# A change to a kernel

A Trainium2 kernel in raw Bass for eight cores. Each change is traced through the code before it is run; then its result is given, and at the end why.

## The kernel

This version passes the check below. Parts that the changes do not touch are left out, as marked.

~~~python
from contextlib import ExitStack
import concourse.bass as bass
from concourse import mybir
F32 = mybir.dt.float32
F32R = mybir.dt.float32r
ALU = mybir.AluOpType
ACT = mybir.ActivationFunctionType
AX = mybir.AxisListType
CORES = 8
P = 128
B, C, HW = 4, 256, 4096
W_IMG = 64
KT = C // P
CH = 512
NC = HW // CH
NP = B * NC
# ... lines 17 to 19 left out
NT = NC * B // CORES
D = C // 8
DV = C // 2
W1 = 2 * D + DV
# ... lines 24 to 31 left out
BN_EPS = 1e-5
EXP_LN_SET = 6
# ... lines 34 to 46 stand in the diff
WEIGHT_X_STEP = PROJECTIONS[PROJECTIONS.index(("tp", NC - 1)) + 1]
BANKS_P = 4
# ... lines 49 to 51 left out
    return next((m for m in range(1, NT) if shift_step(m) == s), None)
W_GH, W_GL = 0, KT * DV
W_TA = W_GL + KT * DV
W_SET = W_TA + KT * P
# ... lines 56 to 67 stand in the diff
        def sem(name):
            return ctx.enter_context(nc.semaphore(name))
        with nc.sbuf_tensor("xl", [P, NC, 2, KT, CH], F32) as xl_t:
# ... lines 71 to 73 left out
            pass
        xs_t = sb("xs", [P, NC, 2, KT, CH], F32R)
# ... lines 76 to 111 stand in the diff
              nc.sbuf_tensor("xT", [P, XTR, TL, XW], F32R) as xT_t):
            pass
        theta4 = sb("theta4", [P, NT, CH], F32R)
# ... lines 115 to 120 left out
        y_t = sb("y", [P, NT, 2, CH], F32R)
# ... lines 122 to 125 left out
        psum = ctx.enter_context(nc.psum_tensor("psum", [P, 8, 512], F32))
# ... lines 127 to 131 left out
            return psum[:, B_STEP] if m == 0 else psum[:, B_STEP + 1]
        xin = [sem(f"xin{i}") for i in range(XRING)]
# ... lines 134 to 148 stand in the diff
        w1_hi, w1_lo = sem("w1_hi"), sem("w1_lo")
        wy_mm, wy_hi, wy_lo = sem("wy_mm"), sem("wy_hi"), sem("wy_lo")
        vt_high, vt_parts = sem("vt_high"), sem("vt_parts")
        vx_mm, vx_hi, vx_lo = sem("vx_mm"), sem("vx_hi"), sem("vx_lo")
        xadd_in = [sem(f"xadd_in{i}") for i in range(2)]
        w_mm, w_sum, w_hi, w_lo = sem("w_mm"), sem("w_sum"), sem("w_hi"), sem("w_lo")
# ... lines 155 to 161 stand in the diff
        one_rows = sem("one_rows")
        g_mm, g_raw, g_bias = sem("g_mm"), sem("g_raw"), sem("g_bias")
        gt_mm, gt_hi, gt_lo = sem("gt_mm"), sem("gt_hi"), sem("gt_lo")
        e1_mm, mx, ex1, ln_done = sem("e1_mm"), sem("mx"), sem("ex1"), sem("ln_done")
        sh_all, sh_hi, sh_two = sem("sh_all"), sem("sh_hi"), sem("sh_two")
        sh_mm, sh_row = sem("sh_mm"), sem("sh_row")
        e2_mm, ex2, pt_hi, pt_lo = sem("e2_mm"), sem("ex2"), sem("pt_hi"), sem("pt_lo")
        pv_mm, o_hi, o_lo = sem("pv_mm"), sem("o_hi"), sem("o_lo")
        y_mm, y_ev, stored = sem("y_mm"), sem("y_ev"), [sem(f"stored{m}") for m in range(KT)]
# ... lines 171 to 183 left out
        def xs(p):
            return xs_t[:, p]
        def xl(p):
            return xl_t[:, p, 1]
        def smc(off, n=1, parts=P):
            return sm[0:parts, off:off + n]
# ... lines 190 to 193 left out
        def tp_bank(p):
            return bank("tp", p)
# ... lines 196 to 201 left out
        def y_bank(t, m):
            return m if t == NT - 1 else B_Y
        def pooled(ap):
# ... lines 205 to 217 stand in the diff
            for n in range(NP):
                b, c = divmod(n, NC)
# ... lines 220 to 226 left out
                if 0 <= n - EARLY_CONSTS_FROM < len(early_consts):
                    sp.dma_start(*early_consts[n - EARLY_CONSTS_FROM]).then_inc(consts, 16)
                if 0 <= n - LATE_CONSTS_FROM < len(late_consts):
                    sp.dma_start(*late_consts[n - LATE_CONSTS_FROM]).then_inc(consts_late, 16)
# ... lines 231 to 233 left out
            for m in range(NT):
                sp.wait_ge(th_hi, m + 1)
                sp.dma_start(theta4[2 * D:3 * D, m].bitcast(F32), theta4[0:D, m].bitcast(F32)).then_inc(th4[m], 16)
# ... lines 237 to 246 left out
            for m in range(KT):
                sp.wait_ge(stored[m], 16 * NT)
        @block.gpsimd
# ... lines 250 to 269 stand in the diff
                part = slice(p * PCH, (p + 1) * PCH)
                pool.wait_ge(phi_hi, p + 1)
                nc.gpsimd.tensor_scalar(phi4[0:D, part], phib[D:2 * D, p % 2], 1.0, 1.0, ALU.mult, ALU.mult).then_inc(phi_two, 1)
                pool.wait_ge(phi_two, p + 1)
                nc.gpsimd.tensor_tensor(phi4[2 * D:3 * D, part], phib[D:2 * D, p % 2], phi4[D:2 * D, part], ALU.subtract).then_inc(phi_lo, 1)
# ... lines 275 to 277 left out
            def probs_hi(s):
# ... lines 279 to 281 left out
                nc.gpsimd.tensor_scalar(pT[:, s % PRING, 0], expT[:, s % PRING], 1.0, 1.0, ALU.mult, ALU.mult).then_inc(pt_hi, 1)
# ... lines 283 to 285 left out
        def _(act):
            def gram_out(b):
                act.wait_ge(gram_mm, NC * (b + 1))
                if b >= 2:
                    act.wait_ge(mid_ev, DVE_RESULTS * (b - 2) + 1)
                for m in range(KT):
# ... lines 292 to 308 stand in the diff
            for n in range(NP):
                if n == 0:
                    for h in range(2):
                        act.wait_ge(xin_first[h], 16)
                        nc.scalar.copy(xT_hi(0)[:, half(h)], xt_in[:, 0, half(h)]).then_inc(tr_hi, 1)
                    continue
                act.wait_ge(xin[n % XRING], chunk_in(n))
                if n >= XTR:
                    act.wait_ge(gram_mm, n - XTR + 1)
# ... lines 318 to 360 stand in the diff
            def weight_g_hi():
                act.wait_ge(w_sum, 2)
# ... lines 363 to 369 stand in the diff
                if p == 0:
                    act.wait_ge(bias_ev, 1)
                nc.scalar.activation(theta4[0:D, p], psum[0:D, tp_bank(p)], ACT.Identity, bias=smc(S_BT, 1, D)).then_inc(th_hi, 1)
# ... lines 373 to 454 left out
        def _(pe):
            def split_product(o, wh, wl, vh, vl, start, stop):
                nc.tensor.matmul(o, wh, vh, start=start, stop=False)
                nc.tensor.matmul(o, wl, vh, start=False, stop=False)
                return nc.tensor.matmul(o, wh, vl, start=False, stop=stop)
            def gram(n):
# ... lines 461 to 463 left out
                else:
                    pe.wait_ge(ones_set, 1)
                if c == 0 and b >= 2:
                    pe.wait_ge(gram_ev, b - 1)
                for t in range(TL):
# ... lines 469 to 473 left out
                    nc.tensor.matmul(gram_bank(b, GRAM_C)[:, 0:SYMW], own[:, 0:P], own[:, 0:SYMW], start=first, stop=last)
                    nc.tensor.matmul(gram_bank(b, GRAM_A)[:, 0:SYMW], low[:, 0:P], own[:, 0:SYMW], start=first, stop=False)
# ... lines 476 to 600 stand in the diff
                for m in range(KT):
                    for k in range(KT):
                        ins = nc.tensor.matmul(psum[:, at, m * W1 + cols.start:m * W1 + cols.stop], a_s[:, k, m * P:(m + 1) * P],
                                               sw1_s[:, k, cols], start=(k == 0), stop=(k == KT - 1))
                ins.then_inc(w_mm, 1)
# ... lines 606 to 622 stand in the diff
                    pe.wait_ge(wy_lo, 1)
# ... lines 624 to 630 stand in the diff
                for k in range(KT):
                    w = wk(W_TA, P)[:, k]
                    ins = split_product(psum[0:2 * D, tp_bank(p)], w[:, 0:2 * D], w[:, 2 * D:4 * D], x_p[:, 0, k], x_p[:, 1, k],
                                        k == 0, k == KT - 1)
                ins.then_inc(th_mm, 1)
# ... lines 636 to 643 stand in the diff
                                        k == 0, k == KT - 1)
                ins.then_inc(g_mm, 1)
            def turn_g(p):
                pe.wait_ge(g_bias, p + 1)
                nc.tensor.transpose(psum[:, g_bank(p), 0:P], gpool[:, p % GPRING], ident[:]).then_inc(gt_mm, 1)
# ... lines 649 to 773 left out
        def _(dve):
            tt, ts, stt, cp = nc.vector.tensor_tensor, nc.vector.tensor_scalar, nc.vector.scalar_tensor_tensor, nc.vector.tensor_copy
            steps = [0]
            def then(ins):
                steps[0] += 1
                ins.then_inc(chain, 1)
                dve.wait_ge(chain, steps[0])
            def gram_sum(b):
                dve.wait_ge(gram_hl, b + 1)
                s, low = s1[:, b % 2], hl[:, b % 2]
# ... lines 784 to 827 stand in the diff
            for n in range(NP):
                b, c = divmod(n, NC)
                if n == 0:
                    for h in range(2):
                        dve.wait_ge(tr_hi, h + 1)
                        tt(xT_lo(0)[:, half(h)], xt_in[:, 0, half(h)], xT_hi(0)[:, half(h)], ALU.subtract).then_inc(tr_lo, 1)
                    continue
                dve.wait_ge(tr_hi, n + 2)
                tt(xT_lo(n), xt_in[:, n % XRING], xT_hi(n), ALU.subtract).then_inc(tr_lo, 1)
# ... lines 837 to 884 stand in the diff
            then(stt(h, r, -0.5, r, ALU.mult, ALU.mult))
            then(tt(h, h, v, ALU.mult))
            then(stt(r, h, 1.5, smc(S_RG, KT), ALU.add, ALU.mult))
            for cols in (slice(DV, W1), slice(0, DV)):
# ... lines 889 to 906 stand in the diff
                tt(w32[:, :, cols], o[:, :, cols], w1T_s[:, :, cols], ALU.add).then_inc(w_sum, 1)
            def weight_tp_lo():
                dve.wait_ge(w_hi, 1)
                tt(wk(W_TA, P)[:, :, 2 * D:4 * D], w32[:, :, DV:W1], wk(W_TA, P)[:, :, 0:2 * D], ALU.subtract).then_inc(w_lo, 1)
            def weight_g_lo():
# ... lines 912 to 918 stand in the diff
            def weight_x_lo():
                dve.wait_ge(wx_hi, 1)
                tt(wxl[:], psum[:, 2, 0:C], wxh[:], ALU.subtract).then_inc(wx_lo, 1)
            def y_out(t, m):
# ... lines 923 to 926 left out
                stt(ostage[:, m], psum[:, y_bank(t, m)], smc(S_FB + m), xadd[:, t % 2, m], ALU.add, ALU.add).then_inc(y_ev, 1)
            def theta_lo(p):
                dve.wait_ge(th_hi, p + 1)
                stt(theta4[D:2 * D, p], psum[0:D, tp_bank(p)], smc(S_BT, 1, D), theta4[0:D, p], ALU.add, ALU.subtract).then_inc(th_lo, 1)
# ... lines 931 to 1008 left out
def kernel(**inputs):
# ... lines 1010 to 1012 left out
    def a(name):
        return np.asarray(inputs[name])
    def tiles(w):
        return np.ascontiguousarray(w.reshape(KT, P, -1).transpose(1, 0, 2))
# ... lines 1017 to 1020 left out
    btp = np.zeros((P, 1), f)
# ... lines 1022 to 1029 stand in the diff
        "w1T": tiles(np.concatenate([a("L1_conv_g_w"), a("L1_conv_theta_w"), a("L1_conv_phi_w")]).T),
        "woT": np.ascontiguousarray(a("L1_conv_out_w").T),
# ... lines 1032 to 1041 left out
    for core in range(CORES):
# ... lines 1043 to 1056 left out
~~~

## The check

Each version is built for the chip and then run in the instruction-level simulator with its race detector on. The run must end, and the outputs must be finite and agree with the reference within bounds. A version can fail by a data race, a semaphore race, a deadlock, NaN or inf, wrong values, a read of memory that it has not written, or a refusal by the build. The simulator fills memory that was never written with NaN and refuses most reads of bytes that still belong to an earlier tile.

## Change 1, to the kernel above

~~~diff
--- before.py
+++ after.py
@@ -34,13 +34,12 @@
 XRING = 8
 XTR = 6
 X_LOADS = {20: 0, 22: 1, 24: 2, 26: 3, 27: 4, 28: 5, 30: 6, 31: 7}
-X_SPLITS = {19: 0, 23: 1, 27: 2, 30: 3}
+X_SPLITS = {19: (0,), 21: (1,), 23: (2,), 27: (3,), 29: (4,), 30: (5,), 31: (6, 7)}
 EARLY_CONSTS_FROM, LATE_CONSTS_FROM = 2, 16
-Q_CHUNK = 8
-FIRST_STAGE, STAGE_STEP = 1, 2
-OWN_A_CHUNK = 2 * NC + FIRST_STAGE + 3 * STAGE_STEP
+FIRST_STAGE, STAGE_STEP = 1, 1
 LEAD = 2
-DVE_X_SPLITS = 4
+OWN_Y_EARLY = {30: 0, 31: 1}
+LATE_SPLITS = 24
 GPRING = 4
 PROJECTED = "ttttttttgggggggg"
 PROJECTIONS = [("tp" if kind == "t" else "g", PROJECTED[:i].count(kind)) for i, kind in enumerate(PROJECTED)]
@@ -56,12 +55,17 @@
 XW = 2 * C + 2
 SYMW = C + 2
 GRAM_A, GRAM_B, GRAM_C = 0, 1, 2
-S_M, S_VAR, S_RT, S_S, S_H, S_CW, S_D, S_FB, S_GB, S_BT, S_BG, S_ONE, S_YV, S_RG, S_V, S_EPS, S_W = \
-    0, 8, 10, 12, 14, 16, 20, 22, 24, 26, 27, 28, 29, 31, 33, 35, 36
+S_VAR, S_RT, S_S, S_H, S_CW, S_D, S_FB, S_GB, S_BT, S_BG, S_RG, S_V, S_EPS, S_W = \
+    0, 2, 4, 6, 8, 12, 14, 16, 18, 19, 20, 22, 24, 26
 V_WB, V_GAM, V_BETA, V_BO, V_BTP, V_BG, V_G, V_BP, V_W = 0, 2, 4, 6, 8, 9, 10, 11, 12
-SYM, TEE, VEE, GRAM_VEE, COV, STAGES = 0, 1, 2, 3, 4, 5
+SYM, TEE, KAY, ZEE, COV, STAGES = 0, 1, 2, 3, 4, 5
 DVE_RESULTS = STAGES - 1
-def nonlocal_then_attention(nc, xT_in, x, wp, wgT, wtb, wwT, ww, w1T, woT, bgB, cols, eye, out):
+SIGNS = (1.0, 1.0, 1.0, -1.0, 1.0, -1.0 / B)
+NX = len(SIGNS)
+U_W = 2 * B + 1
+COV_W = U_W + DV
+ALL_W = COV_W + U_W + 2
+def nonlocal_then_attention(nc, xT_in, x, wpT, wgtT, wtb, wwT, ww, w1T, woT, bgB, cols, eye, out):
     with ExitStack() as ctx:
         def sb(name, shape, dt=F32):
             return ctx.enter_context(nc.sbuf_tensor(name, shape, dt))
@@ -76,36 +80,28 @@
         wset = sb("wset", [P, W_SET], F32R)
         woh, wol = sb("woh", [P, C], F32R), sb("wol", [P, C], F32R)
         ident = sb("ident", [P, P])
-        zero_bp, zero_m = sb("zero_bp", [P, P]), sb("zero_m", [P, KT, P])
-        zero_q, zero_r = sb("zero_q", [P, KT, P]), sb("zero_r", [P, P])
         sm = sb("sm", [P, S_W])
         vc = sb("vc", [P, V_W])
-        one = sb("one", [P, 1])
-        wp_s, wgT_s = sb("wp", [P, C]), sb("wgT", [P, KT, DV])
+        wpT_s, wgtT_s = sb("wpT", [P, KT, DV]), sb("wgtT", [P, KT, C])
         wtb_s, wwT_s = sb("wtb", [P, C + 1]), sb("wwT", [P, C])
-        ww_s, w1T_s = sb("ww", [P, KT, DV]), sb("w1T", [P, KT, W1])
+        ww_s, w1T_s = sb("ww", [P, KT, DV + U_W]), sb("w1T", [P, KT, W1])
         wo_s, bgB_s = sb("wo", [P, C]), sb("bgB", [P, DV])
-        q_s, r_s = sb("q", [P, KT, C]), sb("r", [P, C + 1])
+        r_s = sb("r", [P, KT, DV + NX])
         s1 = sb("s1", [P, 2, KT, SYMW])
         hl = sb("hl", [P, 2, KT, SYMW])
         e_s, t1_s = sb("e", [P, KT, C]), sb("t1", [P, KT, DV])
-        vt_s, evt_s = sb("vt", [P, KT, DV]), sb("evt", [P, KT, DV])
-        gb_s = sb("gb", [P, DV])
-        vc_row, vc_own = sb("vc_row", [P, DV]), sb("vc_own", [P, DV])
-        vm_row, vm_neg = sb("vm_row", [P, DV]), sb("vm_neg", [P, DV])
-        y_own, dev_row = sb("y_own", [P, DV]), sb("dev_row", [P, DV])
-        dev_sum, dev_mean = sb("dev_sum", [P, DV]), sb("dev_mean", [P, DV])
-        y_mean = sb("y_mean", [P, DV])
-        cov = sb("cov", [P, DV])
+        gb_s, k_s = sb("gb", [P, DV]), sb("k", [P, DV])
+        st_s, z_s = sb("st", [P, DV + NX]), sb("z", [P, DV + NX + 1])
+        signs, theta_bias = sb("signs", [P, NX]), sb("theta_bias", [P, NX])
+        offs, minus_own = sb("offs", [P, 2, 3]), sb("minus_own", [P, 2])
+        covu = sb("covu", [P, 2, COV_W])
         v_s, a_s = sb("v", [P, C]), sb("a", [P, KT, C])
         vt_hi, vt_lo = sb("vt_hi", [P, KT, DV], F32R), sb("vt_lo", [P, KT, DV], F32R)
         sww_s = sb("sww", [P, KT, DV])
         w1_parts = sb("w1_parts", [P, KT, 4 * D], F32R)
         wy_parts = sb("wy_parts", [P, 4 * D], F32R)
-        pre_row, pre_sum = sb("pre_row", [P, DV]), sb("pre_sum", [P, DV])
-        pre_mean, pre_y = sb("pre_mean", [P, DV]), sb("pre_y", [P, DV])
         wxh, wxl = sb("wxh", [P, C], F32R), sb("wxl", [P, C], F32R)
-        junk = sb("junk", [P, KT, DV])
+        junk = sb("junk", [P, KT, DV + U_W])
         sw1_s, w32 = sb("sw1", [P, KT, W1]), sb("w32", [P, KT, W1])
         gwo = sb("gwo", [P, C])
         with (nc.sbuf_tensor("in_ring", [P, XRING, TL, C], F32) as xt_in,
@@ -134,15 +130,15 @@
         xin_first = [sem(f"xin_first{h}") for h in range(2)]
         consts, consts_late = sem("consts"), sem("consts_late")
         tr_hi, tr_lo = sem("tr_hi"), sem("tr_lo")
-        ones_set, bp_set = sem("ones_set"), sem("bp_set")
-        q_mm, q_ev = sem("q_mm"), sem("q_ev")
+        ones_set, signs_set, biases_set = sem("ones_set"), sem("signs_set"), sem("biases_set")
         gram_mm, gram_hl, gram_ev = sem("gram_mm"), sem("gram_hl"), sem("gram_ev")
         mid_mm = sem("mid_mm")
         mid_ev = sem("mid_ev")
-        vee_out, gram_vee_out = sem("vee_out"), sem("gram_vee_out")
+        theta_mm, theta_out = sem("theta_mm"), sem("theta_out")
+        s_theta_mm, s_theta_out, z_out, z_cols = sem("s_theta_mm"), sem("s_theta_out"), sem("z_out"), sem("z_cols")
         own_mm, own_ev = sem("own_mm"), sem("own_ev")
         chain = sem("chain")
-        var_mm, col_ev, cw_mm = sem("var_mm"), sem("col_ev"), sem("cw_mm")
+        var_mm = sem("var_mm")
         variance, root = sem("variance"), sem("root")
         d_ready, bias_mm, bias_ev = sem("d_ready"), sem("bias_mm"), sem("bias_ev")
         sw_ready, sww_ready = sem("sw_ready"), sem("sww_ready")
@@ -155,7 +151,7 @@
         wx_mm, wx_hi, wx_lo = sem("wx_mm"), sem("wx_hi"), sem("wx_lo")
         wo_done = sem("wo_done")
         xst = [sem(f"xst{i}") for i in range(NC)]
-        xs_hi, xs_lo, xs_lo_pool = sem("xs_hi"), sem("xs_lo"), sem("xs_lo_pool")
+        xs_hi, xs_lo = sem("xs_hi"), sem("xs_lo")
         th_mm, th_hi, th_lo = sem("th_mm"), sem("th_hi"), sem("th_lo")
         th4 = [sem(f"th4_{i}") for i in range(NT)]
         phi_pool, phi_hi, phi_two, phi_lo = sem("phi_pool"), sem("phi_hi"), sem("phi_two"), sem("phi_lo")
@@ -205,13 +201,15 @@
             return ap.rearrange("p (r i c j) -> p r c i j", i=2, j=2, c=W_IMG // 2)
         def pool_grid(ap):
             return ap.rearrange("p (r c) -> p r c", c=W_IMG // 2)
-        early_consts = ((vc[:], cols), (wp_s[:], wp), (wtb_s[:], wtb), (ident[:], eye), (wgT_s[:], wgT), (bgB_s[:], bgB))
-        late_consts = ((wwT_s[:], wwT), (ww_s[:], ww), (w1T_s[:], w1T), (wo_s[:], woT))
+        early_consts = ((vc[:], cols), (wpT_s[:], wpT), (wtb_s[:], wtb), (ident[:], eye), (wgtT_s[:], wgtT), (bgB_s[:], bgB))
+        late_consts = ((wwT_s[:], wwT), (ww_s[:, :, 0:DV], ww), (w1T_s[:], w1T), (wo_s[:], woT))
         def stages_at(n):
             return [(b, stage) for b in range(B) for stage in range(STAGES) if NC * (b + 1) + FIRST_STAGE + STAGE_STEP * stage == n]
-        FILLS = {(B - 2, GRAM_VEE): 0, (B - 1, SYM): 1, (B - 1, TEE): 2, (B - 1, VEE): 3}
-        def stages_from(n):
-            return [at for later in range(n, NP + STAGE_STEP * STAGES + FIRST_STAGE) for at in stages_at(later)]
+        def own_bank(t):
+            return psum[:, (4, 2, 3, 5)[t]]
+        covu_flat = covu[:].rearrange("p s c -> p (s c)")
+        def u_at(b):
+            return covu[:, :, 2 * b:2 * b + 3]
         block = ctx.enter_context(nc.Block())
         @block.sync
         def _(sp):
@@ -250,20 +248,20 @@
         def _(pool):
             nc.gpsimd.memset(xT_t[:, :, :, C:C + 2].bitcast(F32), 1.0).then_inc(ones_set, 1)
             nc.gpsimd.memset(smc(S_EPS), BN_EPS)
-            nc.gpsimd.memset(one[:], 1.0)
-            nc.gpsimd.memset(zero_m[:], 0.0)
-            nc.gpsimd.memset(zero_q[:], 0.0)
-            nc.gpsimd.memset(zero_r[:], 0.0)
-            nc.gpsimd.memset(zero_bp[:], 0.0).then_inc(ones_set, 1)
-            pool.wait_ge(ones_set, 2)
+            for i, sign in enumerate(SIGNS):
+                nc.gpsimd.memset(signs[:, i:i + 1], sign)
+                ins = nc.gpsimd.memset(theta_bias[:, i:i + 1], sign if i % 3 else 0.0)
+            nc.gpsimd.memset(offs[:], 0.0).then_inc(signs_set, 1)
+            pool.wait_ge(signs_set, 1)
             pool.wait_ge(consts, 16 * len(early_consts))
-            nc.gpsimd.tensor_copy(zero_bp[:, 0:1], vc[:, V_BP:V_BP + 1]).then_inc(bp_set, 1)
-            for p in range(DVE_X_SPLITS, NC):
-                pool.wait_ge(xs_hi, p + 1)
-                nc.gpsimd.tensor_tensor(xs(p)[:, 1], xl(p), xs(p)[:, 0], ALU.subtract).then_inc(xs_lo_pool, 1)
+            nc.gpsimd.tensor_copy(z_s[:, DV + NX:DV + NX + 1], wtb_s[:, C:C + 1])
+            nc.gpsimd.tensor_scalar(theta_bias[:], theta_bias[:], wtb_s[:, C:C + 1], None, ALU.mult).then_inc(biases_set, 1)
+            pool.wait_ge(biases_set, 1)
+            for b in range(B):
+                pool.wait_ge(s_theta_out, b + 1)
+                nc.gpsimd.tensor_tensor(z_s[:, DV:DV + NX], st_s[:, DV:DV + NX], theta_bias[:], ALU.add).then_inc(z_cols, 1)
             pool.wait_ge(gram_mm, NP)
             pool.wait_ge(tr_lo, NP + 1)
-            pool.wait_ge(xs_lo_pool, NC - DVE_X_SPLITS)
             nc.gpsimd.memset(phi4[3 * D:3 * D + 2].bitcast(F32), 1.0).then_inc(one_rows, 1)
             pool.wait_ge(one_rows, 1)
             def keys_out(p):
@@ -292,17 +290,27 @@
                     ins = nc.scalar.activation(hl[:, b % 2, m], gram_bank(b, (GRAM_A, GRAM_B)[m])[:, 0:SYMW], ACT.Copy, scale=1.0 / HW)
                 ins.then_inc(gram_hl, 1)
             def image_out(b, stage):
-                act.wait_ge(mid_mm, STAGES * b + stage + 1)
-                if stage == VEE:
-                    if b == 0:
-                        nc.scalar.copy(vt_hi[:], psum[:, 0, 0:C].rearrange("p (k n) -> p k n", k=KT)).then_inc(vt_high, 1)
-                    if b == 1:
-                        act.wait_ge(vt_parts, 1)
-                    nc.scalar.copy(vt_s[:], psum[:, 0, 0:C].rearrange("p (k n) -> p k n", k=KT))
-                    nc.scalar.copy(vc_own[:] if b == 0 else vc_row[:], psum[:, 0, C:C + P]).then_inc(vee_out, 1)
-                else:
-                    nc.scalar.copy(evt_s[:], psum[:, 1, 0:C].rearrange("p (k n) -> p k n", k=KT))
-                    nc.scalar.copy(vm_row[:], psum[:, 1, C:C + P]).then_inc(gram_vee_out, 1)
+                if stage == TEE:
+                    act.wait_ge(theta_mm, b + 1)
+                    nc.scalar.copy(r_s[:, :, 0:DV], psum[:, 0, 0:C].rearrange("p (k n) -> p k n", k=KT)).then_inc(theta_out, 1)
+                elif stage == KAY:
+                    act.wait_ge(s_theta_mm, b + 1)
+                    if b >= 1:
+                        act.wait_ge(z_cols, b)
+                    nc.scalar.copy(st_s[:], psum[:, 0, C:C + P + NX]).then_inc(s_theta_out, 1)
+                elif stage == ZEE:
+                    act.wait_ge(mid_mm, STAGES * b + ZEE + 1)
+                    nc.scalar.copy(z_s[:, 0:DV], psum[:, 1, 0:DV]).then_inc(z_out, 1)
+            def own_v_out():
+                act.wait_ge(own_mm, 1)
+                nc.scalar.copy(vt_hi[:], psum[:, 1, 0:C].rearrange("p (k n) -> p k n", k=KT)).then_inc(vt_high, 1)
+                nc.scalar.copy(v_s[:], psum[:, 1, C:2 * C]).then_inc(own_ev, 1)
+            def own_a_out():
+                act.wait_ge(own_mm, 2)
+                nc.scalar.copy(a_s[:], psum[:, 1].rearrange("p (k n) -> p k n", k=KT)).then_inc(own_ev, 1)
+            def own_y_hi(t):
+                act.wait_ge(vx_mm, t + 1)
+                nc.scalar.copy(y_t[:, t, 0], own_bank(t)).then_inc(vx_hi, 1)
             def split_hi(p):
                 act.wait_ge(xst[p], 16)
                 nc.scalar.copy(xs(p)[:, 0], xl(p)).then_inc(xs_hi, 1)
@@ -318,43 +326,31 @@
                 nc.scalar.copy(xT_hi(n), xt_in[:, n % XRING]).then_inc(tr_hi, 1)
                 if n % NC == FIRST_STAGE and n > NC:
                     gram_out(n // NC - 1)
-                if n == Q_CHUNK + LEAD:
-                    act.wait_ge(q_mm, 1)
-                    nc.scalar.copy(q_s[:], psum[:, 0].rearrange("p (k n) -> p k n", k=KT))
-                    act.wait_ge(ones_set, 2)
-                    nc.scalar.copy(zero_q[:, :, 0], psum[:, 1, 0:KT])
-                    nc.scalar.copy(zero_r[:, 0:1], psum[:, 1, KT + C:KT + C + 1])
-                    nc.scalar.copy(r_s[:], psum[:, 1, KT:KT + C + 1]).then_inc(q_ev, 1)
                 for b, stage in stages_at(n - LEAD):
-                    if stage in (VEE, GRAM_VEE):
-                        image_out(b, stage)
-                    if (b, stage) == (0, GRAM_VEE):
-                        act.wait_ge(own_mm, 1)
-                        nc.scalar.copy(v_s[:], psum[:, 0, 0:C]).then_inc(own_ev, 1)
-                if n == OWN_A_CHUNK + LEAD:
-                    act.wait_ge(own_mm, 2)
-                    nc.scalar.copy(a_s[:], psum[:, 0].rearrange("p (k n) -> p k n", k=KT)).then_inc(own_ev, 1)
-                if n in X_SPLITS:
-                    split_hi(X_SPLITS[n])
+                    image_out(b, stage)
+                    if (b, stage) == (0, COV):
+                        own_v_out()
+                    if (b, stage) == (1, COV):
+                        own_a_out()
+                if n == LATE_SPLITS:
+                    act.wait_ge(consts_late, 16 * len(late_consts))
+                    nc.scalar.copy(w1_parts[:, :, 0:2 * D], w1T_s[:, :, DV:W1]).then_inc(w1_hi, 1)
+                for p in X_SPLITS.get(n, ()):
+                    split_hi(p)
+            own_y_hi(0)
             gram_out(B - 1)
-            for b, stage in stages_from(NP - LEAD):
-                if stage in (VEE, GRAM_VEE):
-                    image_out(b, stage)
-                if (b, stage) in FILLS:
-                    t = FILLS[b, stage]
-                    if t == 0:
-                        act.wait_ge(consts_late, 16 * len(late_consts))
-                        nc.scalar.copy(w1_parts[:, :, 0:2 * D], w1T_s[:, :, DV:W1]).then_inc(w1_hi, 1)
-                    act.wait_ge(vx_mm, t + 1)
-                    nc.scalar.copy(y_t[:, t, 0], psum[:, tp_bank(t)]).then_inc(vx_hi, 1)
-                    if t < NT - 1:
-                        split_hi(DVE_X_SPLITS + t)
-            split_hi(NC - 1)
+            own_y_hi(1)
+            image_out(B - 1, SYM)
+            own_y_hi(2)
+            image_out(B - 1, TEE)
+            own_y_hi(3)
+            image_out(B - 1, KAY)
+            image_out(B - 1, ZEE)
             act.wait_ge(variance, 1)
             nc.scalar.activation(smc(S_RT, KT), smc(S_VAR, KT), ACT.Sqrt, bias=smc(S_EPS), scale=1.0 / B).then_inc(root, 1)
             nc.scalar.add_instruction(mybir.InstLoadActFuncSet(name=nc.get_next_instruction_name(), act_func_set_id=EXP_LN_SET))
             act.wait_ge(wy_mm, 1)
-            nc.scalar.copy(wy_parts[:, 0:2 * D], psum[:, 0, 0:2 * D]).then_inc(wy_hi, 1)
+            nc.scalar.copy(wy_parts[:, 0:2 * D], psum[:, 1, 448:448 + 2 * D]).then_inc(wy_hi, 1)
             def weight_tp_hi():
                 act.wait_ge(w_sum, 1)
                 nc.scalar.copy(wk(W_TA, P)[:, :, 0:2 * D], w32[:, :, DV:W1]).then_inc(w_hi, 1)
@@ -363,7 +359,7 @@
                 nc.scalar.copy(wk(W_GH, DV), w32[:, :, 0:DV]).then_inc(w_hi, 1)
             def scaled_w():
                 for m in range(KT):
-                    ins = nc.scalar.activation(sww_s[:, m], ww_s[:, m], ACT.Copy, scale=smc(S_S + m))
+                    ins = nc.scalar.activation(sww_s[:, m], ww_s[:, m, 0:DV], ACT.Copy, scale=smc(S_S + m))
                 ins.then_inc(sww_ready, 1)
             def theta_hi(p):
                 act.wait_ge(th_mm, p + 1)
@@ -476,125 +472,101 @@
                     nc.tensor.matmul(gram_bank(b, GRAM_B)[:, 0:SYMW], low[:, P:2 * P], own[:, 0:SYMW], start=first, stop=last)
                     ins = nc.tensor.matmul(gram_bank(b, GRAM_A)[:, SYMW:SYMW + P + 2], own[:, P:2 * P], own[:, P:SYMW], start=False, stop=last)
                 ins.then_inc(gram_mm, 1)
-            def theta_phi_product():
-                pe.wait_ge(consts, 16 * len(early_consts))
-                pe.wait_ge(bp_set, 1)
-                for m in range(KT):
-                    nc.tensor.matmul(psum[:, 0, m * C:(m + 1) * C], wp_s[:, m * P:(m + 1) * P], wtb_s[:, 0:C], start=True, stop=True)
-                    nc.tensor.matmul(psum[:, 1, m:m + 1], wp_s[:, m * P:(m + 1) * P], wtb_s[:, C:C + 1], start=True, stop=True)
-                nc.tensor.matmul(psum[:, 1, KT:KT + C + 1], zero_bp[:], wtb_s[:], start=True, stop=True).then_inc(q_mm, 1)
             def image_product(b, stage):
                 if stage == SYM:
-                    if b == 0:
-                        pe.wait_ge(q_ev, 1)
-                    else:
-                        pe.wait_ge(vee_out, b)
-                        pe.wait_ge(mid_ev, DVE_RESULTS * b - 1)
-                        if b <= 2:
-                            pe.wait_ge(own_ev, b)
-                elif stage == GRAM_VEE:
-                    pe.wait_ge(vee_out, b + 1)
-                else:
-                    pe.wait_ge(mid_ev, DVE_RESULTS * b + (TEE if stage == TEE else VEE))
-                    if stage == COV:
-                        pe.wait_ge(gram_vee_out, b + 1)
-                        if b >= 1:
-                            pe.wait_ge(mid_ev, DVE_RESULTS * b)
-                if stage == SYM:
                     pe.wait_ge(gram_hl, b + 1)
+                    if b >= 1:
+                        pe.wait_ge(mid_ev, DVE_RESULTS * b)
                     for m, k in ((0, 0), (0, 1), (1, 1)):
                         nc.tensor.transpose(psum[:, 0, m * C + k * P:m * C + (k + 1) * P], hl[:, b % 2, k, m * P:(m + 1) * P], ident[:])
                     pe.wait_ge(gram_ev, b + 1)
-                    ins = nc.tensor.transpose(psum[:, 0, C:C + P], s1[:, b % 2, 0, P:2 * P], ident[:])
+                    nc.tensor.transpose(psum[:, 0, C:C + P], s1[:, b % 2, 0, P:2 * P], ident[:]).then_inc(mid_mm, 1)
                 elif stage == TEE:
+                    if b == 1:
+                        pe.wait_ge(vt_parts, 1)
+                    if 1 <= b <= 2:
+                        pe.wait_ge(own_ev, b)
+                    for k in range(KT):
+                        nc.tensor.matmul(psum[:, 1, C:C + P], s1[:, b % 2, k, C:C + 1].to_broadcast([P, P]), wgtT_s[:, k, 0:DV],
+                                         start=(k == 0), stop=(k == KT - 1))
+                    pe.wait_ge(mid_ev, DVE_RESULTS * b + 1)
                     for m in range(KT):
                         for k in range(KT):
-                            nc.tensor.matmul(psum[:, 1, m * P:(m + 1) * P], e_s[:, k, m * P:(m + 1) * P], wgT_s[:, k],
-                                             start=(k == 0), stop=(k == KT - 1))
-                    for k in range(KT):
-                        ins = nc.tensor.matmul(psum[:, 1, C:C + P], zero_m[:, k], wgT_s[:, k], start=(k == 0), stop=(k == KT - 1))
-                elif stage == VEE:
+                            ins = nc.tensor.matmul(psum[:, 1, m * P:(m + 1) * P], e_s[:, k, m * P:(m + 1) * P], wgtT_s[:, k, 0:DV],
+                                                   start=(k == 0), stop=(k == KT - 1))
+                    ins.then_inc(mid_mm, 1)
                     for m in range(KT):
                         for k in range(KT):
-                            nc.tensor.matmul(psum[:, 0, m * P:(m + 1) * P], q_s[:, k, m * P:(m + 1) * P], t1_s[:, k], start=(k == 0), stop=False)
-                        nc.tensor.matmul(psum[:, 0, m * P:(m + 1) * P], r_s[:, m * P:(m + 1) * P], gb_s[:], start=False, stop=True)
+                            ins = nc.tensor.matmul(psum[:, 0, m * P:(m + 1) * P], e_s[:, k, m * P:(m + 1) * P], wgtT_s[:, k, DV:C],
+                                                   start=(k == 0), stop=(k == KT - 1))
+                    ins.then_inc(theta_mm, 1)
+                elif stage == KAY:
+                    pe.wait_ge(mid_ev, DVE_RESULTS * b + 2)
                     for k in range(KT):
-                        nc.tensor.matmul(psum[:, 0, C:C + P], zero_q[:, k], t1_s[:, k], start=(k == 0), stop=False)
-                    ins = nc.tensor.matmul(psum[:, 0, C:C + P], zero_r[:], gb_s[:], start=False, stop=True)
-                elif stage == GRAM_VEE:
-                    for m in range(KT):
-                        for k in range(KT):
-                            nc.tensor.matmul(psum[:, 1, m * P:(m + 1) * P], e_s[:, k, m * P:(m + 1) * P], vt_s[:, k],
-                                             start=(k == 0), stop=(k == KT - 1))
+                        ins = nc.tensor.matmul(psum[:, 1, 3 * P:4 * P], wpT_s[:, k], t1_s[:, k], start=(k == 0), stop=(k == KT - 1))
+                    ins.then_inc(mid_mm, 1)
+                    pe.wait_ge(theta_out, b + 1)
                     for k in range(KT):
-                        ins = nc.tensor.matmul(psum[:, 1, C:C + P], zero_m[:, k], vt_s[:, k], start=(k == 0), stop=(k == KT - 1))
+                        ins = nc.tensor.matmul(psum[:, 0, C:C + P + NX], wgtT_s[:, k, DV:C], r_s[:, k], start=(k == 0), stop=(k == KT - 1))
+                    ins.then_inc(s_theta_mm, 1)
+                elif stage == ZEE:
+                    pe.wait_ge(s_theta_out, b + 1)
+                    pe.wait_ge(mid_ev, DVE_RESULTS * b + 3)
+                    nc.tensor.matmul(psum[:, 1, 0:P], st_s[:, 0:DV], k_s[:], start=True, stop=True).then_inc(mid_mm, 1)
                 else:
-                    at = psum[:, 1, C + P:2 * C]
-                    for k in range(KT):
-                        nc.tensor.matmul(at, evt_s[:, k], vt_s[:, k], start=(k == 0), stop=False)
-                    pe.wait_ge(mid_ev, DVE_RESULTS * b + COV - 1)
-                    ins = nc.tensor.matmul(at, vm_neg[:], vm_row[:], start=False, stop=(b == 0))
-                    if b >= 1:
-                        ins = nc.tensor.matmul(at, dev_row[:], dev_row[:], start=False, stop=(b < B - 1))
-                    if b == B - 1:
-                        ins = nc.tensor.matmul(at, dev_mean[:], dev_sum[:], start=False, stop=True)
-                ins.then_inc(mid_mm, 1)
+                    pe.wait_ge(z_cols, b + 1)
+                    pe.wait_ge(z_out, b + 1)
+                    if b == 0:
+                        pe.wait_ge(biases_set, 1)
+                    nc.tensor.matmul(psum[:, 0, 0:P + NX + 1], k_s[:], z_s[:], start=True, stop=True).then_inc(mid_mm, 1)
             def own_v():
-                for k in range(KT):
-                    ins = nc.tensor.transpose(psum[:, 0, k * P:(k + 1) * P], vt_s[:, k], ident[:])
-                ins.then_inc(own_mm, 1)
+                for m in range(KT):
+                    nc.tensor.matmul(psum[:, 1, m * P:(m + 1) * P], wtb_s[:, m * P:(m + 1) * P], k_s[:], start=True, stop=True)
+                nc.tensor.matmul(psum[:, 1, C:2 * C], k_s[:], wtb_s[:, 0:C], start=True, stop=True).then_inc(own_mm, 1)
             def own_a():
-                pe.wait_ge(own_ev, 1)
-                pe.wait_ge(mid_ev, DVE_RESULTS)
                 pe.wait_ge(consts_late, 16 * len(late_consts))
                 for m in range(KT):
-                    ins = nc.tensor.matmul(psum[:, 0, m * C:(m + 1) * C], wwT_s[:, m * P:(m + 1) * P], v_s[:], start=True, stop=True)
+                    ins = nc.tensor.matmul(psum[:, 1, m * C:(m + 1) * C], wwT_s[:, m * P:(m + 1) * P], v_s[:], start=True, stop=True)
                 ins.then_inc(own_mm, 1)
             def own_y(t):
                 pe.wait_ge(xs_lo, t + 1)
                 pe.wait_ge(vt_parts, 1)
                 for k in range(KT):
-                    ins = split_product(psum[:, tp_bank(t)], vt_hi[:, k], vt_lo[:, k], xs(t)[:, 0, k], xs(t)[:, 1, k], k == 0, k == KT - 1)
+                    ins = split_product(own_bank(t), vt_hi[:, k], vt_lo[:, k], xs(t)[:, 0, k], xs(t)[:, 1, k], k == 0, k == KT - 1)
                 ins.then_inc(vx_mm, 1)
             for n in range(NP):
                 gram(n)
-                if n == Q_CHUNK:
-                    theta_phi_product()
                 for b, stage in stages_at(n):
                     image_product(b, stage)
-                    if n == OWN_A_CHUNK:
+                    if (b, stage) == (0, COV):
+                        own_v()
+                    if (b, stage) == (1, COV):
                         own_a()
-                    if (b, stage) == (0, GRAM_VEE):
-                        own_v()
-                    if (b, stage) in FILLS:
-                        own_y(FILLS[b, stage])
+                if n in OWN_Y_EARLY:
+                    own_y(OWN_Y_EARLY[n])
             def project_first(p, k):
                 if p == 0 and k == 0:
                     pe.wait_ge(w1_lo, 1)
-                if k == 0:
-                    pe.wait_ge(vx_lo, p + 1)
+                if p <= 1 and k == 0:
+                    pe.wait_ge(vx_lo, 1 if p == 0 else NT)
                 w = w1_parts[:, k]
                 split_product(psum[0:2 * D, tp_bank(p)], w[:, 0:2 * D], w[:, 2 * D:4 * D], xs(p)[:, 0, k], xs(p)[:, 1, k], k == 0, False)
             first_parts = iter([(p, k) for p in range(NT) for k in range(KT)])
-            for b, stage in stages_from(NP):
-                image_product(b, stage)
-                if (b, stage) in FILLS:
-                    own_y(FILLS[b, stage])
-                if (b, stage) == (B - 1, GRAM_VEE):
-                    project_first(*next(first_parts))
-                    project_first(*next(first_parts))
-            for i, row in enumerate((vc_own, y_mean)):
-                ins = nc.tensor.matmul(psum[:, 1, i:i + 1], row[:], one[:], start=True, stop=True)
-            ins.then_inc(cw_mm, 1)
+            image_product(B - 1, SYM)
+            own_y(2)
+            image_product(B - 1, TEE)
+            own_y(3)
+            image_product(B - 1, KAY)
+            project_first(*next(first_parts))
+            image_product(B - 1, ZEE)
+            project_first(*next(first_parts))
+            image_product(B - 1, COV)
             project_first(*next(first_parts))
             pe.wait_ge(mid_ev, DVE_RESULTS * B)
             for m in range(KT):
-                ins = nc.tensor.matmul(psum[:, 0, m * P:(m + 1) * P], wwT_s[:, m * P:(m + 1) * P], cov[:], start=True, stop=True)
+                ins = nc.tensor.matmul(psum[:, 0, m * C:m * C + ALL_W], wwT_s[:, m * P:(m + 1) * P], covu_flat[:, 0:ALL_W],
+                                       start=True, stop=True)
             ins.then_inc(var_mm, 1)
-            pe.wait_ge(col_ev, 1)
-            for m in range(KT):
-                ins = nc.tensor.matmul(psum[:, 1, 4 + 2 * m:6 + 2 * m], wwT_s[:, m * P:(m + 1) * P], smc(S_YV, 2), start=True, stop=True)
-            ins.then_inc(cw_mm, 1)
             for part in first_parts:
                 project_first(*part)
             def weight_product(at, cols):
@@ -606,17 +578,17 @@
             pe.wait_ge(sw_ready, 1)
             pe.wait_ge(variance, 1)
             for k in range(KT):
-                ins = nc.tensor.matmul(psum[:, 0, 0:2 * D], ww_s[:, k], sw1_s[:, k, DV:W1], start=(k == 0), stop=(k == KT - 1))
+                ins = nc.tensor.matmul(psum[:, 1, 448:448 + 2 * D], ww_s[:, k, 0:DV], sw1_s[:, k, DV:W1], start=(k == 0), stop=(k == KT - 1))
             ins.then_inc(wy_mm, 1)
             pe.wait_ge(sw_ready, 2)
             weight_product(2, slice(DV, W1))
             pe.wait_ge(d_ready, 1)
             for k in range(KT):
-                ins = nc.tensor.matmul(psum[0:2 * D, 1, 16:17], w1T_s[:, k, DV:W1], smc(S_D + k), start=(k == 0), stop=(k == KT - 1))
+                ins = nc.tensor.matmul(psum[0:2 * D, 0, 500:501], w1T_s[:, k, DV:W1], smc(S_D + k), start=(k == 0), stop=(k == KT - 1))
             ins.then_inc(bias_mm, 1)
             def bias_g_product():
                 for k in range(KT):
-                    ins = nc.tensor.matmul(psum[:, 0, P:P + 1], w1T_s[:, k, 0:DV], smc(S_D + k), start=(k == 0), stop=(k == KT - 1))
+                    ins = nc.tensor.matmul(psum[:, 1, P:P + 1], w1T_s[:, k, 0:DV], smc(S_D + k), start=(k == 0), stop=(k == KT - 1))
                 ins.then_inc(bias_mm, 1)
             def project_second(p):
                 if p == 0:
@@ -624,7 +596,7 @@
                 split_product(psum[0:2 * D, tp_bank(p)], wy_parts[:, 0:2 * D], wy_parts[:, 2 * D:4 * D], y_t[:, p, 0], y_t[:, p, 1],
                               False, True).then_inc(th_mm, 1)
             def project_theta(p):
-                pe.wait_ge(xs_lo_pool, p - DVE_X_SPLITS + 1)
+                pe.wait_ge(xs_lo, p + 1)
                 if p == NT:
                     pe.wait_ge(w_lo, 1)
                 x_p = xs(p)
@@ -636,8 +608,7 @@
             def project_g(p):
                 if p == 0:
                     pe.wait_ge(w_lo, 2)
-                if p >= DVE_X_SPLITS:
-                    pe.wait_ge(xs_lo_pool, p - DVE_X_SPLITS + 1)
+                pe.wait_ge(xs_lo, p + 1)
                 x_p = xs(p)
                 for k in range(KT):
                     ins = split_product(psum[:, g_bank(p)], wk(W_GH, DV)[:, k], wk(W_GL, DV)[:, k], x_p[:, 0, k], x_p[:, 1, k],
@@ -784,44 +755,48 @@
                 stt(s[:, 0], gram_bank(b, GRAM_C)[:, 0:SYMW], 1.0 / HW, low[:, 0], ALU.mult, ALU.add)
                 stt(s[:, 1, P:SYMW], gram_bank(b, GRAM_A)[:, SYMW:SYMW + P + 2], 1.0 / HW, low[:, 1, P:SYMW], ALU.mult, ALU.add)
                 cp(s[:, 1, 0:P], low[:, 1, 0:P]).then_inc(gram_ev, 1)
+                if b == 0:
+                    dve.wait_ge(signs_set, 1)
+                dve.wait_ge(gram_ev, b + 1)
+                for k in range(KT):
+                    ts(r_s[:, k, DV:DV + NX], signs[:], s[:, k, C:C + 1], None, ALU.mult)
             def image_result(b, stage):
-                if stage != GRAM_VEE:
-                    dve.wait_ge(mid_mm, STAGES * b + stage + 1)
+                if stage == ZEE:
+                    return
+                dve.wait_ge(mid_mm, STAGES * b + stage + 1)
+                mean = s1[:, b % 2, :, C:C + 1]
                 if stage == SYM:
-                    if b == 0:
-                        dve.wait_ge(ones_set, 2)
-                    cp(smc(S_M + KT * b, KT), s1[:, b % 2, :, C])
-                    cp(zero_m[:, :, 0], s1[:, b % 2, :, C])
                     ins = tt(e_s[:], psum[:, 0].rearrange("p (k n) -> p k n", k=KT), s1[:, b % 2, :, 0:C], ALU.add)
                 elif stage == TEE:
                     for m in range(KT):
-                        stt(t1_s[:, m], bgB_s[:], smc(S_M + KT * b + m), psum[:, 1, m * P:(m + 1) * P], ALU.mult, ALU.add)
-                    ins = tt(gb_s[:], psum[:, 1, C:C + P], bgB_s[:], ALU.add)
-                elif stage == GRAM_VEE:
-                    dve.wait_ge(gram_vee_out, b + 1)
-                    ins = ts(vm_neg[:], vm_row[:], -1.0, None, ALU.mult)
+                        ins = stt(t1_s[:, m], bgB_s[:], mean[:, m], psum[:, 1, m * P:(m + 1) * P], ALU.mult, ALU.add)
+                    tt(gb_s[:], psum[:, 1, C:C + P], bgB_s[:], ALU.add).then_inc(chain, 1)
+                    steps[0] += 1
+                elif stage == KAY:
+                    dve.wait_ge(chain, steps[0])
+                    ins = stt(k_s[:], gb_s[:], vc[:, V_BP:V_BP + 1], psum[:, 1, 3 * P:4 * P], ALU.mult, ALU.add)
+                else:
+                    columns = psum[:, 0, P:P + NX].rearrange("p (s c) -> p s c", s=2)
                     if b == 0:
-                        ins = tt(y_own[:], vm_row[:], vc_own[:], ALU.add)
+                        cp(covu[:, 1, U_W:U_W + 2], psum[:, 0, P + 1:P + NX + 1:NX - 1])
+                        then(tt(u_at(0), columns, offs[:], ALU.add))
+                        ins = cp(covu[:, 0, U_W:COV_W], psum[:, 0, 0:P])
                     else:
-                        tt(dev_row[:], vm_row[:], pre_row[:], ALU.add)
-                        ins = tt(dev_sum[:], vm_row[:], pre_row[:] if b == 1 else pre_sum[:], ALU.add)
-                    if b == B - 1:
-                        stt(dev_mean[:], vm_row[:], -1.0 / B, pre_mean[:], ALU.mult, ALU.add)
-                        ins = stt(y_mean[:], vm_row[:], 1.0 / B, pre_y[:], ALU.mult, ALU.add)
-                else:
-                    if b == 0:
-                        ins = cp(cov[:], psum[:, 1, C + P:2 * C])
-                    else:
-                        ins = tt(cov[:], psum[:, 1, C + P:2 * C], cov[:], ALU.add)
+                        tt(u_at(b), columns, offs[:], ALU.add).then_inc(chain, 1)
+                        steps[0] += 1
+                        ins = tt(covu[:, 0, U_W:COV_W], psum[:, 0, 0:P], covu[:, 0, U_W:COV_W], ALU.add)
                 ins.then_inc(mid_ev, 1)
-            def mean_rows(b):
-                dve.wait_ge(vee_out, b + 1)
-                then(tt(pre_row[:], vc_row[:], y_own[:], ALU.subtract))
-                if b >= 2:
-                    then(tt(pre_sum[:], dev_sum[:], pre_row[:], ALU.add))
-                if b == B - 1:
-                    then(ts(pre_mean[:], pre_sum[:], -1.0 / B, None, ALU.mult))
-                    then(tt(pre_y[:], y_own[:], pre_mean[:], ALU.subtract))
+                if stage == COV and b == 0:
+                    ts(minus_own[:], covu[:, :, 2], -1.0, None, ALU.mult)
+                    then(ts(offs[:, :, 1:3], covu[:, :, 1:3], -1.0, None, ALU.mult))
+                    then(nc.vector.memset(covu[:, :, 1], 0.0))
+                elif stage == COV and b < B - 1:
+                    dve.wait_ge(chain, steps[0])
+                    then(tt(offs[:, :, 2], covu[:, :, 2 * b + 2], minus_own[:], ALU.add))
+            def own_v_lo():
+                dve.wait_ge(vt_high, 1)
+                dve.wait_ge(own_ev, 1)
+                tt(vt_lo[:], psum[:, 1, 0:C].rearrange("p (k n) -> p k n", k=KT), vt_hi[:], ALU.subtract).then_inc(vt_parts, 1)
             def split_x(p):
                 dve.wait_ge(xs_hi, p + 1)
                 tt(xs(p)[:, 1], xl(p), xs(p)[:, 0], ALU.subtract).then_inc(xs_lo, 1)
@@ -837,48 +812,46 @@
                 if b >= 1 and c == FIRST_STAGE:
                     gram_sum(b - 1)
                 for done, stage in stages_at(n - LEAD):
-                    if stage != VEE:
-                        image_result(done, stage)
-                    elif done >= 1:
-                        mean_rows(done)
-                    if (done, stage) == (0, GRAM_VEE):
-                        dve.wait_ge(vt_high, 1)
-                        tt(vt_lo[:], vt_s[:], vt_hi[:], ALU.subtract).then_inc(vt_parts, 1)
-                if n in X_SPLITS:
-                    split_x(X_SPLITS[n])
-            gram_sum(B - 1)
-            def own_y_lo(t):
-                dve.wait_ge(vx_hi, t + 1)
-                tt(y_t[:, t, 1], psum[:, tp_bank(t)], y_t[:, t, 0], ALU.subtract).then_inc(vx_lo, 1)
-            for b, stage in stages_from(NP - LEAD):
-                if stage != VEE:
-                    image_result(b, stage)
-                else:
-                    mean_rows(b)
-                if (b, stage) == (B - 1, GRAM_VEE):
-                    dve.wait_ge(cw_mm, 1)
-                    cp(smc(S_YV, 2), psum[:, 1, 0:2]).then_inc(col_ev, 1)
-                if (b, stage) == (B - 2, COV):
-                    own_y_lo(0)
-                elif b == B - 1 and stage in (TEE, VEE):
-                    own_y_lo(stage)
-                elif (b, stage) == (B - 1, COV):
-                    own_y_lo(NT - 1)
-                if (b, stage) == (B - 1, SYM):
+                    image_result(done, stage)
+                    if (done, stage) == (0, COV):
+                        own_v_lo()
+                if n == LATE_SPLITS:
                     dve.wait_ge(consts_late, 16 * len(late_consts))
                     then(ts(gwo[:], wo_s[:], vc[:, V_G:V_G + 1], None, ALU.mult))
                     then(cp(woh[:], gwo[:]))
                     tt(wol[:], gwo[:], woh[:], ALU.subtract).then_inc(wo_done, 1)
                     dve.wait_ge(w1_hi, 1)
                     tt(w1_parts[:, :, 2 * D:4 * D], w1T_s[:, :, DV:W1], w1_parts[:, :, 0:2 * D], ALU.subtract).then_inc(w1_lo, 1)
+                for p in X_SPLITS.get(n, ()):
+                    split_x(p)
+            def own_y_lo(t):
+                dve.wait_ge(vx_hi, t + 1)
+                tt(y_t[:, t, 1], own_bank(t), y_t[:, t, 0], ALU.subtract).then_inc(vx_lo, 1)
+            own_y_lo(0)
+            gram_sum(B - 1)
+            image_result(B - 1, SYM)
+            own_y_lo(1)
+            image_result(B - 1, TEE)
+            own_y_lo(2)
+            image_result(B - 1, KAY)
+            own_y_lo(3)
+            image_result(B - 1, COV)
             dve.wait_ge(var_mm, 1)
+            products = psum[:, 0].rearrange("p (k n) -> p k n", k=KT)
+            then(cp(ww_s[:, :, DV:DV + U_W], products[:, :, 0:U_W]))
             for m in range(KT):
-                ins = nc.vector.tensor_tensor_reduce(out=junk[:, m], in0=psum[:, 0, m * P:(m + 1) * P], in1=ww_s[:, m], scale=1.0,
+                ins = nc.vector.tensor_tensor_reduce(out=junk[:, m], in0=products[:, m, U_W:U_W + DV + U_W], in1=ww_s[:, m], scale=1.0,
                                                      scalar=0.0, op0=ALU.mult, op1=ALU.add, accum_out=smc(S_VAR + m))
             ins.then_inc(variance, 1)
             dve.wait_ge(variance, 1)
             v, r, h = smc(S_V, KT), smc(S_S, KT), smc(S_H, KT)
             ts(v, smc(S_VAR, KT), 1.0 / B, BN_EPS, ALU.mult, ALU.add)
+            cw = smc(S_CW, 2 * KT).rearrange("p (m j) -> p m j", m=KT)
+            for m in range(KT):
+                ins = ts(cw[:, m], products[:, m, ALL_W - 2:ALL_W], vc[:, V_WB + m:V_WB + m + 1], None, ALU.add)
+            then(ins)
+            then(tt(smc(S_D, KT), cw[:, :, 1], cw[:, :, 0], ALU.subtract))
+            then(stt(smc(S_D, KT), products[:, :, U_W - 1], -1.0 / B, smc(S_D, KT), ALU.mult, ALU.add))
             dve.wait_ge(root, 1)
             then(nc.vector.reciprocal(r, smc(S_RT, KT)))
             tt(smc(S_RG, KT), r, vc[:, V_GAM:V_GAM + KT], ALU.mult)
@@ -889,18 +862,12 @@
                 for m in range(KT):
                     ins = ts(sw1_s[:, m, cols], w1T_s[:, m, cols], smc(S_S + m), None, ALU.mult)
                 ins.then_inc(sw_ready, 1)
-            dve.wait_ge(cw_mm, 2)
-            cw = smc(S_CW, 2 * KT).rearrange("p (m j) -> p m j", m=KT)
-            for m in range(KT):
-                ins = ts(cw[:, m], psum[:, 1, 4 + 2 * m:6 + 2 * m], vc[:, V_WB + m:V_WB + m + 1], None, ALU.add)
-            then(ins)
-            then(tt(smc(S_D, KT), cw[:, :, 0], cw[:, :, 1], ALU.subtract))
             dve.wait_ge(wy_hi, 1)
-            tt(wy_parts[:, 2 * D:4 * D], psum[:, 0, 0:2 * D], wy_parts[:, 0:2 * D], ALU.subtract).then_inc(wy_lo, 1)
+            tt(wy_parts[:, 2 * D:4 * D], psum[:, 1, 448:448 + 2 * D], wy_parts[:, 0:2 * D], ALU.subtract).then_inc(wy_lo, 1)
             then(tt(smc(S_D, KT), smc(S_D, KT), smc(S_S, KT), ALU.mult))
             tt(smc(S_D, KT), smc(S_D, KT), vc[:, V_BETA:V_BETA + KT], ALU.add).then_inc(d_ready, 1)
             dve.wait_ge(bias_mm, 1)
-            ts(smc(S_BT, 1, 2 * D), psum[0:2 * D, 1, 16:17], vc[0:2 * D, V_BTP:V_BTP + 1], None, ALU.add).then_inc(bias_ev, 1)
+            ts(smc(S_BT, 1, 2 * D), psum[0:2 * D, 0, 500:501], vc[0:2 * D, V_BTP:V_BTP + 1], None, ALU.add).then_inc(bias_ev, 1)
             def weight_sum(i, cols):
                 dve.wait_ge(w_mm, i + 1)
                 o = psum[:, 2 + i, 0:KT * W1].rearrange("p (k n) -> p k n", k=KT)
@@ -912,7 +879,7 @@
                 dve.wait_ge(w_hi, 2)
                 tt(wk(W_GL, DV), w32[:, :, 0:DV], wk(W_GH, DV), ALU.subtract).then_inc(w_lo, 1)
                 dve.wait_ge(bias_mm, 2)
-                ts(smc(S_BG), psum[:, 0, P:P + 1], vc[:, V_BG:V_BG + 1], None, ALU.add).then_inc(bias_ev, 1)
+                ts(smc(S_BG), psum[:, 1, P:P + 1], vc[:, V_BG:V_BG + 1], None, ALU.add).then_inc(bias_ev, 1)
             def output_bias():
                 then(ts(smc(S_GB, KT), vc[:, V_BO:V_BO + KT], vc[:, V_G:V_G + 1], None, ALU.mult))
                 tt(smc(S_FB, KT), smc(S_D, KT), smc(S_GB, KT), ALU.add)
@@ -1022,8 +989,8 @@
     btp[0:D, 0] = a("L1_conv_theta_b")
     btp[D:2 * D, 0] = a("L1_conv_phi_b")
     shared = {
-        "wp": a("L0_conv_phi_w"),
-        "wgT": tiles(a("L0_conv_g_w").T),
+        "wpT": tiles(a("L0_conv_phi_w").T),
+        "wgtT": tiles(np.concatenate([a("L0_conv_g_w"), a("L0_conv_theta_w")]).T),
         "wtb": np.concatenate([a("L0_conv_theta_w"), a("L0_conv_theta_b").reshape(-1, 1)], 1),
         "wwT": np.ascontiguousarray(a("L0_conv_w_w").T),
         "ww": tiles(a("L0_conv_w_w")),
~~~

### Trace

1. Hunks in order.
 - Constants: `X_SPLITS` becomes tuples, `STAGE_STEP` 1, stages SYM, TEE, KAY, ZEE, COV, with `U_W` = 9, `COV_W` = 137, `ALL_W` = 148.
 - Buffers: `zero_*`, `q`, `vt` and the row buffers go; `k`, `st`, `z`, `signs`, `offs`, `covu` arrive; `ww_s` widens to 137.
 - Semaphores: `bp_set`, `q_mm`, `q_ev`, `vee_out`, `col_ev`, `cw_mm`, `xs_lo_pool` go; `signs_set`, `biases_set`, `theta_*`, `s_theta_*`, `z_*` arrive.
 - SP: early constants now include `wpT` and `wgtT`; `own_bank` gives banks 4, 2, 3, 5.
 - Pool: sign and bias setup, then a per-image `z_cols` add.
 - ACT: new `image_out`, `own_v_out`, `own_a_out`, `own_y_hi`.
 - PE: `theta_phi_product` removed; new image products in banks 0 and 1; new tail.
 - DVE: `r_s` columns in `gram_sum`, new `image_result`, new variance and bias code.
 - Host: `wpT`, `wgtT`.

2. Stage schedule. `stages_at` fires at n = 8(b+1)+1+stage: b=0 at 9..13, b=1 at 17..21, b=2 at 25..29, b=3 after the loop. ACT and DVE run them at n+2, so b=2 ends at 31, inside NP = 32. `mid_mm` counts 5 per image and `mid_ev` 4 (ZEE gives none). SYM(1) waits `mid_ev` 4, which is COV(0); TEE(0) waits 1; KAY(0) waits 2; ZEE(0) waits 3. The counts agree.

3. Does the schedule deadlock? PE at n=10 waits for SYM's `mid_ev` from DVE at n=11; DVE there needs ACT's copy 11, which needs `gram_mm` of 11-6+1 = 6. PE at n=13 waits for `z_out` from ACT at n=14, needing `gram_mm` 9. Both counts are already met. In the tail, DVE's `own_y_lo(3)` precedes COV(3), and `project_first` for (1,0) waits `vx_lo` 4 only after PE issued `own_y(3)` and COV(3). No cycle shows.

4. Arithmetic. KAY gives `wpT_s` against `t1_s`, so k = Wp·t1 + bp·(Wg m + bg). `st_s` is Wt E Wtᵀ, ZEE is its product with k, and COV multiplies by kᵀ. Column signs are (1,1,1 | -1,1,-1/4). The first column pair subtracts the image mean's outer product; the second adds the deviation from image 0; the third carries the deviation sum. `u_at(3)` covers 6:9, inside `U_W` = 9. `products[:, m, 9:146]` is 137 wide and matches `ww_s`. The step-5 read `P + 1:P + NX + 1:NX - 1` picks P+1 and P+6, giving image 0's mean and the bias column. `S_D` becomes W·(kᵀbt) minus W·mean, the old meaning. The algebra closes.

5. Reuse of `st_s`, `z_s`, `r_s`, `e_s`. ACT's `st_s` write waits `z_cols` b, and ZEE(b-1) precedes `s_theta_mm` on PE. Pool's `z_s` columns for image b follow `s_theta_out`, hence follow COV(b-1) in PE order. The next image's `r_s` columns follow DVE's COV wait. `e_s` is rewritten only after a later `mid_mm`. All ordered.

6. Removed block: `theta_phi_product`. It held `pe.wait_ge(consts, 16 * len(early_consts))` and `pe.wait_ge(bp_set, 1)`, the only printed PE waits on the early constants before the first image, and SYM(0) formerly followed them. Question: what now orders PE's first use of `ident`?
 At n=9, SYM(0) runs `pe.wait_ge(gram_hl, b + 1)` and then `nc.tensor.transpose(..., hl[:, b % 2, k, m * P:(m + 1) * P], ident[:])`. `gram_hl` comes from ACT's `gram_out(0)`, which waits only `gram_mm` 8; ACT's loop waits `xin` and `gram_mm`. DVE's `gram_sum(0)` waits `gram_hl` and `signs_set`. Pool raises `signs_set` on the `offs` memset, before its own `pool.wait_ge(consts, ...)`. No printed path carries `consts` to PE.
 The first consts-dependent wait on PE is `z_cols`/`biases_set` in COV(0), at n=13. By then SYM has read `ident`, TEE has read `wgtT_s`, and KAY has read `wpT_s`; DVE's TEE has also read `bgB_s`.

7. Can the later `xin` loads stand in for that wait? The constants are issued at SP iterations 2 to 7, and chunk 9 is a later DMA on the same queue. By the Trainium skill's DMA page, a data descriptor issued later may finish its write before an earlier one, and completion is not FIFO per issuing engine; only the full semaphore count shows landing. Chunk 9's semaphore therefore likely proves nothing about `ident`. Some `gram` lines are left out, but they stand unchanged from a version whose printed consts wait was in the removed block. On the printed lines, the `ident` DMA write and PE's read are unordered: a data race on every schedule, even if the bytes normally land long before.

8. TEE on DVE. `ins = stt(t1_s[:, m], ...)` is the instruction that later gets `mid_ev`, while `tt(gb_s[:], psum[:, 1, C:C + P], ...)` is issued after it and increments only `chain`. Does PE wait for that `tt`? KAY waits `mid_ev` 4b+2, met when the `stt` ends, and then writes `psum[:, 1, 3 * P:4 * P]`. That is bank 1 on all quadrants while DVE reads columns 256:384 of bank 1. The bytes are disjoint, but the PSUM page says a PE write against a VectorE read of one bank × quadrant collides whatever the columns. Nothing orders them: a second conflict, reached after step 6's.

9. Other bank-1 sharing. `own_v_lo` waits both `vt_high` and `own_ev`, so DVE does not read beside ACT. TEE(1) waits `vt_parts` and `own_ev` 1, TEE(2) waits `own_ev` 2. These close.

10. DVE chains. In COV(0) `then(tt(u_at(0)...))` precedes the read of `covu[:, :, 2]`, and the memset of column 1 follows the waited `offs` write. In KAY, `dve.wait_ge(chain, steps[0])` covers `gb_s`. For b=1 and 2 the chain wait covers the `u_at` write before `offs` changes. Sound. For late constants, PE `own_a`, ACT and DVE all still wait `consts_late`.

11. Weighing. Stages, counts and algebra hold. The earliest fault is the lost `consts` wait on PE: SYM(0) reads `ident` with no order after its DMA, followed by `wgtT_s`, `bgB_s` and `wpT_s`. The bank-1 overlap of the `gb_s` read with KAY is the second, of the same class. Values would probably come out right, so the expected failure is the race detector's report of a data race.

Verdict before the run: it fails with a data race (chance of passing: 10 in 100).

### Result

The version failed with a data race.

~~~text
PsumBankConflict: PSUM bank conflict (core 0): PE WRITE(psum) and the earlier DVE READ(psum) both use PSUM bank 1, partitions 0-31, and nothing orders them: the earlier instruction is DVE instruction #23 and engine PE is only synchronized with DVE instructions through #22.
Prior Instruction I-1943 : DVE TensorTensor out=[dt.float32@gb_set:[[128, 128], [1, 128]]] in=[dt.float32@psum_set+768:[[4096, 128], [1, 128]], dt.float32@bgB_set:[[128, 128], [1, 128]]] op=AluOpType.add  update:S[chain]++1
Current Instruction I-896 :  PE Matmult wait:S[mid_ev]>=2 out=[dt.float32@psum_set+896:[[4096, 128], [1, 128]]] in=[dt.float32@t1_set:[[256, 128], [1, 128]], dt.float32@wpT_set:[[256, 128], [1, 128]]] start_tensor_calc=True stop_tensor_calc=False tile_size=(128, 128) tile_position=(0, 0) 
~~~

## Why change 1 failed

Another version passed the same check. Against the failing version (the hunks that bear on the fault; one other is left out):

~~~diff
--- before.py
+++ after.py
@@ -134,7 +134,7 @@
         gram_mm, gram_hl, gram_ev = sem("gram_mm"), sem("gram_hl"), sem("gram_ev")
         mid_mm = sem("mid_mm")
         mid_ev = sem("mid_ev")
-        theta_mm, theta_out = sem("theta_mm"), sem("theta_out")
+        bias_row_mm, bias_row_out, theta_mm, theta_out = sem("bias_row_mm"), sem("bias_row_out"), sem("theta_mm"), sem("theta_out")
         s_theta_mm, s_theta_out, z_out, z_cols = sem("s_theta_mm"), sem("s_theta_out"), sem("z_out"), sem("z_cols")
         own_mm, own_ev = sem("own_mm"), sem("own_ev")
         chain = sem("chain")
@@ -290,7 +291,10 @@
                     ins = nc.scalar.activation(hl[:, b % 2, m], gram_bank(b, (GRAM_A, GRAM_B)[m])[:, 0:SYMW], ACT.Copy, scale=1.0 / HW)
                 ins.then_inc(gram_hl, 1)
             def image_out(b, stage):
-                if stage == TEE:
+                if stage == SYM:
+                    act.wait_ge(bias_row_mm, b + 1)
+                    nc.scalar.copy(gb_s[:], psum[:, 1, C:C + P]).then_inc(bias_row_out, 1)
+                elif stage == TEE:
                     act.wait_ge(theta_mm, b + 1)
                     nc.scalar.copy(r_s[:, :, 0:DV], psum[:, 0, 0:C].rearrange("p (k n) -> p k n", k=KT)).then_inc(theta_out, 1)
                 elif stage == KAY:
@@ -481,14 +485,16 @@
                         nc.tensor.transpose(psum[:, 0, m * C + k * P:m * C + (k + 1) * P], hl[:, b % 2, k, m * P:(m + 1) * P], ident[:])
                     pe.wait_ge(gram_ev, b + 1)
                     nc.tensor.transpose(psum[:, 0, C:C + P], s1[:, b % 2, 0, P:2 * P], ident[:]).then_inc(mid_mm, 1)
-                elif stage == TEE:
                     if b == 1:
                         pe.wait_ge(vt_parts, 1)
                     if 1 <= b <= 2:
                         pe.wait_ge(own_ev, b)
                     for k in range(KT):
                         nc.tensor.matmul(psum[:, 1, C:C + P], s1[:, b % 2, k, C:C + 1].to_broadcast([P, P]), wgtT_s[:, k, 0:DV],
-                                         start=(k == 0), stop=(k == KT - 1))
+                                         start=(k == 0), stop=False)
+                    nc.tensor.matmul(psum[:, 1, C:C + P], ident[:], bgB_s[:], start=False, stop=True).then_inc(bias_row_mm, 1)
+                elif stage == TEE:
+                    pe.wait_ge(bias_row_out, b + 1)
                     pe.wait_ge(mid_ev, DVE_RESULTS * b + 1)
                     for m in range(KT):
                         for k in range(KT):
@@ -770,10 +776,8 @@
                 elif stage == TEE:
                     for m in range(KT):
                         ins = stt(t1_s[:, m], bgB_s[:], mean[:, m], psum[:, 1, m * P:(m + 1) * P], ALU.mult, ALU.add)
-                    tt(gb_s[:], psum[:, 1, C:C + P], bgB_s[:], ALU.add).then_inc(chain, 1)
-                    steps[0] += 1
                 elif stage == KAY:
-                    dve.wait_ge(chain, steps[0])
+                    dve.wait_ge(bias_row_out, b + 1)
                     ins = stt(k_s[:], gb_s[:], vc[:, V_BP:V_BP + 1], psum[:, 1, 3 * P:4 * P], ALU.mult, ALU.add)
                 else:
                     columns = psum[:, 0, P:P + NX].rearrange("p (s c) -> p s c", s=2)
~~~

The pair is in stage TEE on DVE. The `stt` into `t1_s` is issued first and later takes `ins.then_inc(mid_ev, 1)`; then `tt(gb_s[:], psum[:, 1, C:C + P], bgB_s[:], ALU.add).then_inc(chain, 1)` reads bank 1, columns 256 to 383. PE's KAY waits only `pe.wait_ge(mid_ev, DVE_RESULTS * b + 2)`, which is 2 for image 0. That count is met when the second `stt` ends, one DVE instruction before the `tt`: the message's "#23" against "through #22". PE then writes `psum[:, 1, 3 * P:4 * P]`, columns 384 to 511 of the same bank. No byte overlaps; the deciding rule is the PSUM page's and the message's: two engines on one bank and quadrant conflict whatever the columns.

The repair deletes the `tt`. PE adds `bgB_s` with an `ident` matmul, ACT copies the row under `bias_row_mm`, and TEE waits `pe.wait_ge(bias_row_out, b + 1)` before touching bank 1 again. The `mid_ev` bump then sits on DVE's last bank-1 read, a cure. One other hunk of the passing version is not printed; by the line offsets it adds one line ahead of ACT's part and none in PE's.

A chip could be harmed: the page measured `PSUM_COLLISION` and wrong reads for a PE write overlapping a VectorE read, disjoint columns included. Whether the two overlap in time here is not run.

The trace in hindsight. Right class, but the verdict led with a wrong cause; the reported pair is step 8's, ranked second.

Steps 7 and 11 are not borne out: "a data race on every schedule". Step 6's finding, that no printed line carries `consts` to PE before COV(0), stands only for the printed lines. The run went past SYM(0) and TEE(0) to KAY(0) with no report on `ident`, and the repair adds no `consts` wait on PE yet passes. The claim was drawn from the printed lines alone, with `gram` and SP lines left out.

Step 10 holds for what it claims: the `chain` wait covers `gb_s` on DVE. That wait orders nothing on PE, which is where step 8's fault lies. Step 2's counts and step 8's columns 256:384 recount correctly. The passing version has no `tt`, so step 8's fault is gone.

To carry over. When a stage's completion increment sits on one instruction and another PSUM read follows it on the same engine, check that the next writer of that bank waits for the later read, even at disjoint columns.
